# A change to a kernel

A Trainium2 kernel in raw Bass. Each change is traced through the code before it is run; then its result is given, and at the end why.

## The inputs

From the reference program:

~~~python
kernel_name = 'mk_xattn_seq_d4_seqx_r4_81c7d5'
~~~

The reference program's inputs, by name, type and shape:

~~~text
x: float32 [16, 256, 256]
ctx_1024: float32 [16, 77, 256]
itok_BxS2_4_31999: int32 [16, 77]
ctxb_2048x64: float32 [16, 77, 64]
L0_xattn_ln1_g: float32 [256]
L0_xattn_ln1_b: float32 [256]
L0_xattn_ln2_g: float32 [256]
L0_xattn_ln2_b: float32 [256]
L0_xattn_ln3_g: float32 [256]
L0_xattn_ln3_b: float32 [256]
L0_xattn_a1_wq: float32 [256, 256]
L0_xattn_a1_wk: float32 [256, 256]
L0_xattn_a1_wv: float32 [256, 256]
L0_xattn_a1_wo: float32 [256, 256]
L0_xattn_a1_bo: float32 [256]
L0_xattn_a2_wq: float32 [256, 256]
L0_xattn_a2_wk: float32 [256, 256]
L0_xattn_a2_wv: float32 [256, 256]
L0_xattn_a2_wo: float32 [256, 256]
L0_xattn_a2_bo: float32 [256]
L0_xattn_ff_w1: float32 [256, 2048]
L0_xattn_ff_b1: float32 [2048]
L0_xattn_ff_w2: float32 [1024, 256]
L0_xattn_ff_b2: float32 [256]
L0_xattn_d_q1: float32 [1]
L0_xattn_d_k1: float32 [1]
L0_xattn_d_v1: float32 [1]
L0_xattn_d_w1: float32 [1]
L0_xattn_d_q2: float32 [1]
L0_xattn_d_k2: float32 [1]
L0_xattn_d_v2: float32 [1]
L0_xattn_d_w2: float32 [1]
L1_xattn_sa_norm_w: float32 [256]
L1_xattn_sa_wq: float32 [256, 256]
L1_xattn_sa_wk: float32 [256, 256]
L1_xattn_sa_wv: float32 [256, 256]
L1_xattn_sa_wo: float32 [256, 256]
L1_xattn_ca_norm_w: float32 [256]
L1_xattn_ca_wq: float32 [256, 256]
L1_xattn_ca_wk: float32 [256, 256]
L1_xattn_ca_wv: float32 [256, 256]
L1_xattn_ca_wo: float32 [256, 256]
L1_xattn_mlp_norm_w: float32 [256]
L1_xattn_w_gate: float32 [256, 1024]
L1_xattn_w_up: float32 [256, 1024]
L1_xattn_w_down: float32 [1024, 256]
L2_xattn_A: float32 [64, 64]
L2_xattn_Bmat: float32 [256, 64]
L2_xattn_Cmat: float32 [64, 256]
L2_xattn_W_in: float32 [256, 256]
L2_xattn_b_in: float32 [256]
L2_xattn_W_qkv: float32 [768, 256]
L2_xattn_b_qkv: float32 [768]
L2_xattn_W_o: float32 [256, 256]
L2_xattn_b_o: float32 [256]
L2_xattn_W_prog: float32 [256, 64]
L2_xattn_b_prog: float32 [256]
L2_xattn_g1: float32 [256]
L2_xattn_beta1: float32 [256]
L2_xattn_g2: float32 [256]
L2_xattn_beta2: float32 [256]
L3_xattn_Wq: float32 [256, 256]
L3_xattn_Wkv: float32 [256, 512]
L3_xattn_Wfc: float32 [256, 256]
L3_xattn_bfc: float32 [256]
L3_xattn_gamma: float32 [256]
L3_xattn_beta: float32 [256]
~~~

## The kernel

This version passes the check below. Parts that the changes do not touch are left out, as marked.

~~~python
from contextlib import ExitStack
import concourse.bass as bass
import concourse.mybir as mybir
from concourse.alu_op_type import AluOpType as ALU
ACT = mybir.ActivationFunctionType
F32 = mybir.dt.float32
BF16 = mybir.dt.bfloat16
X = mybir.AxisListType.X
P = 128
BATCH, TOKENS, D = 16, 256, 256
CTX = 77
KT = D // P
TT = TOKENS // P
STREAMS = 3
LATE = 3
HID = 1024
MT = HID // P
STATE = 64
# ... lines 19 to 22 left out
HOP, DRAIN, SWITCH = 0.05, 0.15, 1.3
# ... lines 24 to 36 left out
        self.wq, self.wk, self.wv, self.wo, self.ln, self.next = wq, wk, wv, wo, ln, nxt
# ... lines 38 to 44 left out
ATTENTIONS = [
# ... lines 46 to 51 left out
A1, A2, SA, CA, MH = ATTENTIONS
# ... lines 53 to 55 left out
RESIDUAL_BIAS = {"ln1": "a1_bo", "ln2": "a2_bo", "ln3": "ff_b2", "lnq": "b_o", "lnu": "b_prog"}
BEFORE = {"ln2": "a1", "ln3": "a2", "sa_n": "geglu", "ca_n": "sa", "mlp_n": "ca", "lnq": "swiglu", "lnu": "mh"}
def table_of(task):
    engine, kind, what = task[0:3]
# ... lines 60 to 62 left out
def dense_of(task):
    _, kind, a, part, p = task
# ... lines 65 to 67 left out
    if kind in ("scores", "weigh"):
# ... lines 69 to 72 left out
def kind_of(task):
    engine, kind, a, _, _ = task
# ... lines 75 to 87 left out
class Plan:
    def __init__(self):
        self.us, self.after, self.fills, self.lag, self.nudges = {}, {}, {}, {}, ()
# ... lines 91 to 98 left out
        for t, before in self.after.items():
# ... lines 100 to 114 left out
        self.banks, self.prior = {}, {}
        at = {t: n for n, t in enumerate(sorted(self.us, key=lambda t: -rest[t]))}
# ... lines 117 to 165 left out
    def keep_busy(self, order):
        tasks = [("tensor", *t) for t in order["tensor"]]
        work = [(self.end[t] - self.us[t], self.end[t], dense_of(t)) for t in tasks]
        takers = {key: taker for t in tasks for key, _, taker in self.fills[t]}
        last, free, first, more = [None] * 8, 0.0, 0, []
        self.idle = {}
        for n, t in enumerate(tasks):
            start = work[n][0]
            while work[first][1] < free - WINDOW:
                first += 1
            more = [m for m in more if m[1] > free - WINDOW]
            when, bank = min((self.end[takers[last[b]]] + HOP if last[b] else 0.0, b) for b in range(8))
            begin = max(free, when)
            room = int(max(0.0, start - begin - SLACK) / FILL)
            if room:
                near = [w for w in work[first:n + 40] if w[0] < start + WINDOW] + more
                count = 0
                while count < room and self.least(near + [(begin, begin + count * FILL, count)], free, start) < ENOUGH:
                    count += 1
                if count:
                    self.idle[t] = bank, last[bank], count
                    more.append((begin, begin + count * FILL, count))
            for key, _, _ in self.fills[t]:
                for b in self.banks[key]:
                    last[b] = key
            free = work[n][1]
# ... lines 192 to 201 left out
def plan():
# ... lines 203 to 206 left out
    def norm(name, p, *before):
# ... lines 208 to 215 left out
        bias = work.add("pool", "bias", name, 0, p, 1.35, x, used) if name in RESIDUAL_BIAS else None
# ... lines 217 to 277 left out
        for half in range(a.halves):
# ... lines 279 to 311 left out
        before = list(before)
# ... lines 313 to 330 left out
    for p in range(BATCH):
# ... lines 332 to 351 left out
        h, bias = norm("lnu", p, x)
# ... lines 353 to 357 left out
def plan3():
    work = Plan()
    last = len(UNITS3) - 1
# ... lines 361 to 393 left out
PLAN, PLAN3 = plan(), plan3()
PLAN.nudges = NUDGES
ORDER, ORDER3 = PLAN.order(), PLAN3.order()
FF1, FF2 = 4096, 8192
class Signal:
    def __init__(self, nc, ctx, name, counts, by=1):
        self.sem, self.name = ctx.enter_context(nc.semaphore(name)), name
        self.counts = counts.setdefault(name, {})
        self.by, self.n = by, 0
    def next(self, key):
        self.n += 1
        self.counts[key] = self.n
        return self.sem, self.by
    def at(self, key):
        return self.sem, self.by * self.counts.get(key, 1)
class Banks:
    def __init__(self, nc, ctx, prefix, counts, psum, signals, work):
        self.full = ctx.enter_context(nc.semaphore(f"{prefix}full"))
        self.jobs = counts.setdefault(prefix + "banks", {})
        self.releases = counts.setdefault(prefix + "releases", {})
        self.work, self.psum, self.signals, self.n = work, psum, signals, 0
    def tile(self, key):
        return self.psum[:, self.work.banks[key][0], :]
# ... lines 417 to 423 left out
    def at(self, key):
        return self.full, self.jobs.get(key, 1)
# ... lines 426 to 428 left out
    def release(self, key):
        name, result = self.releases.get(key, (None, None))
        return name and self.signals[name].at(result)
    def freed_by(self, key):
        return [(self.signals[self.releases[k][0]], self.releases[k][1]) for k in self.work.prior[key] if k in self.releases]
def bcast(ap, shape):
    return ap.broadcast_to(shape)
def build(nc, t, counts):
    with ExitStack() as ctx:
        def sb(name, shape, dt=F32):
            return ctx.enter_context(nc.sbuf_tensor(name, shape, dt))
        signals = {}
        def sig(name, by=1):
            signals[name] = Signal(nc, ctx, name, counts, by)
            return signals[name]
        psum = ctx.enter_context(nc.psum_tensor("psum", [P, 8, 512], F32))
# ... lines 445 to 454 left out
        half = sb("half", [P, 4])
        wb = sb("wb", [P, KT, STATE])
        bb = sb("bb", [STATE, 1])
        a_pad = sb("a_pad", [P, P])
        cw = sb("cw", [P, D])
        pm = sb("pm", [P, BATCH])
# ... lines 461 to 466 left out
        work_ = [sb(f"work{p}", [P, 6144]) for p in range(STREAMS)] * BATCH
# ... lines 468 to 481 left out
        free0 = w[0]
        S = free0[:, 0:4096].rearrange("p (b t) -> p b t", b=BATCH)
        G = free0[:, 4096:8192].rearrange("p (b t) -> p b t", b=BATCH)
# ... lines 485 to 490 left out
        def kB(a, p):
            first, size = (0, KT * TOKENS) if a is A1 else (768, KT * CTX)
# ... lines 493 to 501 left out
        def uT(p):
            return work_[p][0:STATE, 512:768]
# ... lines 504 to 542 left out
        setup_in = ctx.enter_context(nc.semaphore("setup_in"))
        w1_in = ctx.enter_context(nc.semaphore("w1_in"))
        w2_in = ctx.enter_context(nc.semaphore("w2_in"))
        w0_in = [ctx.enter_context(nc.semaphore(f"w0_in{n}")) for n in range(3)]
        consts = ctx.enter_context(nc.semaphore("consts"))
        cmask = ctx.enter_context(nc.semaphore("cmask"))
        setup_v = ctx.enter_context(nc.semaphore("setup_v"))
# ... lines 550 to 555 stand in the diff
        c_loaded = [sig(f"c_loaded{p}", 16) for p in range(STREAMS)]
        r_stored = [sig(f"r_stored{p}", 16) for p in range(STREAMS)]
        turned = [sig(f"turned{n}", 16) for n in range(STREAMS * HELD)]
        u_stored = [sig(f"u_stored{p}", 16) for p in range(STREAMS)]
# ... lines 560 to 590 left out
        def take_bank(eng, banks, key, *needs):
# ... lines 592 to 595 left out
            for need, needed in needs:
                if need in freed and need.counts[freed[need]] > need.counts.get(needed, 0):
                    continue
                freed.pop(need, None)
# ... lines 600 to 605 stand in the diff
                eng.dma_start(cols[:, :], t["cols"]).then_inc(setup_in, 16)
                eng.dma_start(scal[:, :], t["scalars"].partition_broadcast(P)).then_inc(setup_in, 16)
                eng.dma_start(rows[:, :, :], t["rows"].partition_broadcast(P)).then_inc(setup_in, 16)
                eng.dma_start(area(0, 1024, 640), t["w_drive"]).then_inc(setup_in, 16)
                eng.wait_ge(cmask, 2)
                eng.dma_start(a_pad[0:STATE, 0:STATE], t["AT"]).then_inc(setup_in, 16)
                eng.dma_start(cw[:, :], t["cw"]).then_inc(setup_in, 16)
# ... lines 613 to 615 left out
                ctx_all = t["ctx"]
                def load(what, n, b):
# ... lines 618 to 621 left out
                    elif what == "ctx":
# ... lines 623 to 626 left out
                    else:
                        if b >= STREAMS:
                            eng.wait_ge(*r_stored[b % STREAMS].at(b - STREAMS))
                        eng.dma_start(x_res[b][:, :, :], x_all[b]).then_inc(*x_loaded[b % STREAMS].next(b))
                def turn(a, part, p):
# ... lines 632 to 640 left out
                    if a is A1:
                        dst = ptb(p)[:, 8 * i:8 * i + 8, tile * P:(tile + 1) * P]
                    else:
                        dst = ptb2(p)[:, 16 * ft + 8 * i:16 * ft + 8 * i + 8, :]
                    eng.dma_start(dst, rounded_part(a, u, i, p), transpose=True).then_inc(*turned[part_slot(u, i, p)].next((a.name, u, i, p)))
# ... lines 646 to 651 stand in the diff
                eng.memset(ident[:, :], 0.0).then_inc(cmask, 1)
                eng.memset(identb[:, :], 0.0).then_inc(cmask, 1)
                eng.memset(mask16[:, :], 1.0).then_inc(cmask, 1)
                eng.memset(onesp[:, :], 1.0).then_inc(cmask, 1)
                eng.memset(half[:, :], -0.5).then_inc(consts, 1)
# ... lines 657 to 688 left out
                def bias(name, n, p):
# ... lines 690 to 692 left out
                def spread(a, what, p):
                    if what == "q":
                        if a is A1 and p >= STREAMS:
                            eng.wait_ge(*u_stored[p % STREAMS].at(p - STREAMS))
                        eng.sem_inc(passed, 1)
                        eng.wait_ge(*q_ready_v.at((a.name, p)))
                        eng.tensor_scalar(qB(p), temp("q", p), -MAGIC, 1.0, ALU.add, ALU.mult).then_inc(*qB_ready.next((a.name, p)))
# ... lines 700 to 703 left out
                    else:
                        src = kc[:, p % STREAMS, :, :].rearrange("p a b -> p (a b)")
                        if p >= STREAMS:
                            eng.wait_ge(*banks.at(("s", A2.name, len(A2.units) - 1, 1, p - STREAMS)))
# ... lines 708 to 711 left out
                def probs(a, part, p):
# ... lines 713 to 715 left out
                    eng.tensor_tensor(e, e, bcast(rsum[:, stat(p, u, i), :].unsqueeze(2), [P, 8, CTX]), ALU.mult) \
                        .then_inc(*probs_ready_p.next((a.name, u, i, p)))
                def round_off(a, part, p):
# ... lines 719 to 721 left out
                    eng.tensor_scalar(e, e, 1.0, MAGIC, ALU.mult, ALU.add).then_inc(*even.next((a.name, u, i, p)))
# ... lines 723 to 725 left out
                    eng.tensor_scalar(rounded_part(a, u, i, p), e, -MAGIC, 1.0, ALU.add, ALU.mult) \
                        .then_inc(*probs_ready_p.next((a.name, u, i, p)))
                def whole(a, part, p):
# ... lines 729 to 732 left out
                    eng.tensor_scalar(rounded_part(a, u, i, p).rearrange("p (c n) -> p c n", n=P)[:, :, 0:CTX],
                                      e_part(a, u, i, p).rearrange("p (c n) -> p c n", n=CTX), -MAGIC, 1.0, ALU.add, ALU.mult) \
                        .then_inc(*whole_ready.next((a.name, u, i, p)))
# ... lines 736 to 741 stand in the diff
                wd = area(0, 1024, 640)
                for m in range(KT):
                    for k in range(KT):
                        eng.matmul(psum[:, 0, m * STATE:(m + 1) * STATE], wd[:, k * D + m * P:k * D + (m + 1) * P],
                                   wd[:, 512 + k * STATE:512 + (k + 1) * STATE], start=(k == 0), stop=(k == KT - 1))
                for k in range(KT):
                    mm = eng.matmul(psum[0:STATE, 1, 0:1], wd[:, 512 + k * STATE:512 + (k + 1) * STATE],
# ... lines 749 to 826 left out
                def soft_scores(a, part, p):
                    half, tile, i = part
# ... lines 829 to 858 left out
                def scores_t(a, part, p):
                    half, kt, i = part
# ... lines 861 to 935 left out
                def down(name, n, p):
                    w2 = w[0 if name == "geglu" else 1][:, FF2:FF2 + 2048].rearrange("p (m n) -> p m n", m=MT)
# ... lines 938 to 946 left out
                def drive(a, n, p):
                    key = ("u", p)
                    ready(key, (hT_ready, ("lnu", p)))
                    for k in range(KT):
                        mm = eng.matmul(banks.tile(key)[0:STATE, 0:TOKENS], wb[:, k, :], hT[p][:, k, :],
                                        start=(k == 0), stop=(k == KT - 1))
                    mm.then_inc(*banks.filled(key))
                steps = {"norm": norm, "context_keys": context_keys, "context_values": context_values, "keys": keys,
# ... lines 955 to 968 stand in the diff
                eng.wait_ge(setup_in, 96)
                eng.wait_ge(setup_t, 1)
                eng.tensor_copy(wb[:, :, :].rearrange("p a b -> p (a b)"), psum[:, 0, 0:KT * STATE]).then_inc(setup_v, 1)
                eng.reciprocal(qs[:, :, 0:4], scal[:, :].rearrange("p (a c) -> p a c", a=2)).then_inc(setup_v, 1)
                sv = scal[:, :].rearrange("p (a c) -> p a c", a=2)
                eng.tensor_tensor(qs[:, :, 4:5], sv[:, :, 0:1], sv[:, :, 1:2], ALU.mult).then_inc(setup_v, 1)
                eng.tensor_tensor(qs[:, :, 5:6], sv[:, :, 2:3], sv[:, :, 3:4], ALU.mult).then_inc(setup_v, 1)
                eng.wait_ge(setup_v, 4)
                eng.tensor_scalar(qs[:, :, 4:5], qs[:, :, 4:5], float(A1.dh) ** -0.5, None, ALU.mult).then_inc(setup_v, 1)
                eng.wait_ge(cmask, 8)
                eng.wait_ge(consts, 3)
                for j in range(2):
                    eng.reduce_sum(par[:, j:j + 1], mask16[:, j::2], X).then_inc(setup_v, 1)
                    eng.reduce_sum(par[:, 4 + j:5 + j], ident[:, 16 * (1 - j)::32], X).then_inc(setup_v, 1)
                eng.wait_ge(setup_v, 9)
                eng.tensor_scalar(par[:, 2:4], par[:, 0:2], float(SA.dh) ** -0.5, None, ALU.mult).then_inc(setup_v, 1)
                eng.tensor_copy(sel[:, :], bcast(par[:, 5:6], [P, CTX])).then_inc(setup_v, 1)
                eng.wait_ge(setup_v, 11)
                def norm_tiles(name, p):
                    if name == "lnc":
                        return STREAMS + p % STREAMS, CTX, 1, ctok[p][:, :].unsqueeze(1), ctok[p][:, :].unsqueeze(1)
                    src = x_res[p]
                    return p % STREAMS, P, TT, src[:, :, :], xhat[p][:, :, :]
                def moments_of(name, _, p):
                    q, n, tt, src, dst = norm_tiles(name, p)
# ... lines 994 to 1013 left out
                def normalise(name, _, p):
                    q, n, tt, src, dst = norm_tiles(name, p)
# ... lines 1016 to 1061 left out
                def maxima(a, u, p):
# ... lines 1063 to 1072 left out
                    eng.tensor_reduce(m, s, X, ALU.max, negate=True).then_inc(*norm_step.next(("max", a.name, u, i, p)))
                    eng.wait_ge(*norm_step.at(("max", a.name, u, i, p)))
                    if a is A1:
                        eng.scalar_tensor_tensor(out=nbias[:, r, 0:4], in0=m, scalar=qs[:, ATTENTIONS.index(a), 4:5],
                                                 in1=onesp[:, 0:4], op0=ALU.mult, op1=ALU.mult).then_inc(*max_ready.next(("max", a.name, u, i, p)))
# ... lines 1078 to 1083 left out
                def soft_maxima(a, part, p):
                    half, tile, i = part
# ... lines 1086 to 1102 left out
                def shift(a, half, p):
                    key = ("t", a.name, half, p)
                    eng.wait_ge(*banks.at(key))
                    if a is MH:
                        eng.tensor_copy(tn(p).rearrange("p f t -> p (f t)"), banks.tile(key)) \
                            .then_inc(*banks.released(key, shifted, (a.name, half, p)))
                        return
                    for j in range(2):
                        eng.scalar_tensor_tensor(out=qx(p)[:, j, half, :], in0=banks.tile(key)[:, 0:TOKENS],
                                                 scalar=par[:, 4 + j:5 + j], in1=qx(p)[:, j, half, :],
                                                 op0=ALU.mult, op1=ALU.add) \
                            .then_inc(*banks.released(key, shifted, (a.name, half, p) if j else (a.name, half, p, 0)))
                def outputs(a, ft, p):
                    key = ("o", a.name, ft, p)
                    eng.wait_ge(*banks.at(key))
                    if a is MH:
# ... lines 1119 to 1123 left out
                        eng.transpose(rc(p)[:, ft, :], bcast(few.unsqueeze(2), [P, 8, 32])).then_inc(*rc_ready.next((a.name, ft, p)))
# ... lines 1125 to 1143 left out
                def probs(a, part, p):
# ... lines 1145 to 1178 left out
                def hidden(name, m, p):
                    key = ("f", name, m, p)
                    eng.wait_ge(*gate_ready.at((name, m, p)))
                    if name == "geglu":
                        ins = eng.scalar_tensor_tensor(out=actT(p)[:, m, :], in0=banks.tile(key)[:, 0:TOKENS],
                                                       scalar=cols[:, FFB + m:FFB + m + 1], in1=gate(m, p),
                                                       op0=ALU.add, op1=ALU.mult)
                    else:
                        eng.scalar_tensor_tensor(out=gate(m, p), in0=gate(m, p), scalar=1.0, in1=banks.tile(key)[:, 0:TOKENS],
                                                 op0=ALU.add, op1=ALU.mult).then_inc(*gated.next((name, m, p)))
                        eng.wait_ge(*gated.at((name, m, p)))
                        ins = eng.scalar_tensor_tensor(out=actT(p)[:, m, :], in0=gate(m, p), scalar=0.5,
                                                       in1=banks.tile(key)[:, TOKENS:2 * TOKENS], op0=ALU.mult, op1=ALU.mult)
                    ins.then_inc(*banks.released(key, act_ready, (name, m, p)))
                steps = {"moments": moments_of, "normalise": normalise, "context_keys": context_keys,
                         "context_values": context_values, "keys": keys, "queries": queries, "values": values,
                         "maxima": maxima, "shift": shift, "probs": probs, "round": round_off, "outputs": outputs,
# ... lines 1196 to 1201 stand in the diff
                eng.wait_ge(w0_in[0], 16)
                for n, (a, b) in enumerate(((2048, 4096), (4096, 10240))):
                    eng.dma_start(w[0][:, a:b], t["w_l0"][:, a:b]).then_inc(w0_in[n + 1], 16)
# ... lines 1205 to 1207 left out
                eng.activation(bb[:, :], psum[0:STATE, 1, 0:1], ACT.Copy).then_inc(setup_a, 1)
# ... lines 1209 to 1212 left out
                def norm(name, n, p):
# ... lines 1214 to 1220 left out
                    for ft in range(KT):
                        dst = ctxT[:, p % STREAMS, ft, :] if name == "lnc" else hT[p][:, ft, :]
                        eng.activation(dst, banks.tile(key)[:, ft * n:(ft + 1) * n], ACT.Identity,
                                       bias=col(b, ft) if b else 0.0, scale=col(g, ft)) \
# ... lines 1225 to 1246 left out
                def context_keys(a, n, p):
# ... lines 1248 to 1262 left out
                    eng.wait_ge(*kbd_ready.at((A2.name, p)))
# ... lines 1264 to 1266 left out
                def context_values(a, n, p):
# ... lines 1268 to 1273 left out
                    eng.wait_ge(*v_ready_v.at((A2.name, p)))
# ... lines 1275 to 1277 left out
                def keys(a, n, p):
# ... lines 1279 to 1283 left out
                    for j in range(2):
                        eng.activation(kx(a, p)[:, j, :, :].rearrange("p f t -> p (f t)"), banks.tile(key), ACT.Identity,
                                       bias=par[:, 4 + j:5 + j], scale=par[:, j:j + 1]) \
                            .then_inc(*banks.released(key, kT_ready, (a.name, p) if j else (a.name, p, 0)))
                def queries(a, n, p):
# ... lines 1289 to 1293 left out
                    for j in range(2):
                        if a is MH:
                            ins = eng.activation(qT(p)[:, j, :], banks.tile(key)[:, j * TOKENS:(j + 1) * TOKENS], ACT.Identity,
                                                 bias=bqs[:, j:j + 1], scale=float(a.dh) ** -0.5)
# ... lines 1298 to 1315 left out
                def exps(a, u, p):
# ... lines 1317 to 1329 left out
                    for h in range(4):
                        ins = eng.activation(e[:, h * TOKENS:(h + 1) * TOKENS], s[:, h, :], ACT.Exp,
                                             bias=nbias[:, r, h:h + 1], scale=qs[:, ATTENTIONS.index(a), 4:5],
                                             accum_out=sums[:, r, h:h + 1])
                    ins.then_inc(*banks.released(key, exp_done, (a.name, u, i, p)))
                def soft_exps(a, part, p):
                    half, kt, i = part
# ... lines 1337 to 1345 left out
                    eng.activation(pt(n, p)[0:a.kp, :], banks.pair(key)[0:a.kp, :, :].rearrange("p r n -> p (r n)"), ACT.Exp) \
                        .then_inc(*banks.released(key, exp_done, (a.name, half, kt, i, p)))
                def outputs(a, ft, p):
                    key = ("o", a.name, ft, p)
                    eng.wait_ge(*banks.at(key))
                    eng.activation(oT[p][:, ft, :], banks.tile(key)[:, 0:TOKENS], ACT.Identity,
                                   scale=qs[:, ATTENTIONS.index(a), 5:6]) \
                        .then_inc(*banks.released(key, oT_ready, (a.name, ft, p)))
                def hidden(name, m, p):
# ... lines 1355 to 1358 left out
                    if name == "geglu":
                        c = FFB + MT + m
                        ins = eng.activation(gate(m, p), banks.tile(key)[:, TOKENS:2 * TOKENS], ACT.Gelu,
                                             bias=cols[:, c:c + 1])
                    else:
                        ins = eng.activation(gate(m, p), banks.tile(key)[:, 0:TOKENS], ACT.Tanh, scale=0.5)
                    ins.then_inc(*gate_ready.next((name, m, p)))
# ... lines 1366 to 1376 stand in the diff
                res_all = t["res"].rearrange("s b p t d -> (s b) p t d")
                steps = {"norm": norm, "squares": squares_of, "normalise": normalise,
                         "context_keys": context_keys, "context_values": context_values, "keys": keys,
                         "queries": queries, "values": values, "exps": exps, "outputs": outputs,
# ... lines 1381 to 1401 stand in the diff
        kv_in = ctx.enter_context(nc.semaphore("kv_in"))
        kv_full = ctx.enter_context(nc.semaphore("kv_full"))
        kv_taken = ctx.enter_context(nc.semaphore("kv_taken"))
        spare = w[1][:, :]
        def rows_at(n):
            return spare[:, n * TT * D:(n + 1) * TT * D].rearrange("p (t d) -> p t d", t=TT)
        res_in, dec, decb, yhat = ([rows_at(n + k) for k in range(LATE)] * BATCH for n in range(0, 4 * LATE, LATE))
        result = [tiles(area(p, 4096, TT * D), TT) for p in range(LATE)] * BATCH
# ... lines 1410 to 1416 stand in the diff
        kx3 = [k.rearrange("p (j f n) -> p j f n", j=2, f=KT) for k in kx3]
        v3 = [area(n % LATE, 4608 + n // LATE * 256, 256) for n in range(BATCH)]
        wq3, wk3, wv3, wo3 = (w3[:, n * 512:(n + 1) * 512].rearrange("p (k n) -> p k n", k=KT) for n in range(4))
        last3 = len(UNITS3) - 1
        def pt3(b):
# ... lines 1422 to 1427 stand in the diff
        def slot3(u, b):
            return b % LATE * HELD + u % HELD
# ... lines 1430 to 1457 stand in the diff
                        eng.tensor_scalar(kx3[b][:, j, :, :].rearrange("p f n -> p (f n)"), psum[:, 1, 0:KT * CTX], par[:, j:j + 1], None, ALU.mult)
                    eng.tensor_copy(v3[b][0:CTX, :], psum[0:CTX, 1, D:2 * D]).then_inc(kv_taken, 1)
# ... lines 1460 to 1473 stand in the diff
                               stop=True, skip_group_check=True).then_inc(ag_done, 1)
                def idle(bank):
                    eng.matmul(psum[:, bank, 0:BESIDE], beside[:, 0:P], beside[:, 0:BESIDE], start=True, stop=True)
                def keys_of(b, ft):
                    if not b and not ft:
                        eng.wait_ge(kv_in, 16 * BATCH)
# ... lines 1480 to 1482 left out
                    for k in range(KT):
                        eng.matmul(psum[:, 1, ft * CTX:(ft + 1) * CTX], wk3[:, k, ft * P:(ft + 1) * P], ctx3[b][:, k, :],
                                   start=(k == 0), stop=(k == KT - 1))
                def values_of(b, k):
                    mm = eng.matmul(psum[0:CTX, 1, D:2 * D], ctx3[b][:, k, :], wv3[:, k, :], start=(k == 0), stop=(k == KT - 1))
                    if k == KT - 1:
# ... lines 1489 to 1496 stand in the diff
                    elif piece < KT:
                        keys_of(b, piece)
                    else:
                        values_of(b, piece - KT)
            @block.scalar
            def _(eng):
                eng.wait_ge(au_done, 1)
                def step(n):
                    eng.activation(G[0:STATE, :, n + 1], z[0:STATE, n, :], ACT.Silu) \
                        .then_inc(g_ready, 1)
                step(0)
                for n in range(1, TOKENS - 1):
# ... lines 1509 to 1515 stand in the diff
        decT_ready, q3_ready = sig("decT_ready"), sig("q3_ready")
# ... lines 1517 to 1531 stand in the diff
                eng.wait_ge(late_in, 32)
                def state_of(_, n, b):
                    if b >= LATE:
                        eng.wait_ge(*banks3.at(("dec", b - LATE)))
                    at = b
                    eng.tensor_tensor(state[b], S[:, at, :], G[:, at, :], ALU.add).then_inc(*state_ready.next(b))
                def with_bias(_, n, b):
                    eng.wait_ge(*dec_ready.at(b))
                    if b >= LATE:
                        eng.wait_ge(*yhat_ready.at(b - LATE))
                    eng.tensor_tensor(decb[b], dec[b], bcast(rows3[:, 0:1, :], [P, TT, D]), ALU.add) \
                        .then_inc(*decb_ready.next(b))
                def rstds(_, n, b):
                    p = b % LATE
                    eng.wait_ge(*moments3.at(("ms", b)))
                    eng.tensor_tensor(rstd[p][:, :], ms[p][:, :], half[:, 0:TT], ALU.pow).then_inc(*rstd3.next(b))
                def gamma(_, n, b):
# ... lines 1549 to 1551 left out
                    eng.tensor_tensor(result[b], yhat[b], bcast(rows3[:, 1:2, :], [P, TT, D]), ALU.mult) \
# ... lines 1553 to 1561 left out
            def _(eng):
# ... lines 1563 to 1565 left out
                def columns(key, wt, src, n, *needs):
# ... lines 1567 to 1571 left out
                    mm.then_inc(*banks3.filled(key))
                def decoded(_, n, b):
# ... lines 1574 to 1578 left out
                    mm.then_inc(*banks3.filled(key))
                def turn(_, n, b):
# ... lines 1581 to 1586 left out
                    mm.then_inc(*banks3.filled(key))
                def queries(_, n, b):
                    columns(("q", b), wq3, lambda k: hT[b % LATE][:, k, :], TOKENS, (decT_ready, b))
                def scores(_, u, b):
# ... lines 1591 to 1593 left out
                    for j in range(2):
                        for r in range(2):
                            g = slice(64 * i + 32 * r, 64 * i + 32 * r + 32)
                            mm = eng.matmul(banks3.pair(key)[0:CTX, r, j * TOKENS:(j + 1) * TOKENS], kx3[b][g, j, ft, :],
                                            qT3(b)[g, ft, :], start=True, stop=True)
                    mm.then_inc(*banks3.filled(key))
                def weigh(_, ft, b):
                    key = ("o", ft, b)
                    ready(key, (v_scaled, (UNITS3.index((ft, 1)), b)))
                    for h in range(2):
                        for c in range(4):
                            n = ft * 8 + 2 * c + h
                            mm = eng.matmul(banks3.tile(key)[32 * c:32 * c + 32, 0:TOKENS], vs[b][0:CTX, n, 16 - 16 * h:48 - 16 * h],
                                            pt3(b)[0:CTX, n, :], start=(h == 0), stop=(h == 1))
                    mm.then_inc(*banks3.filled(key))
                def out(_, n, b):
                    key = ("y", b)
                    ready(key, (o3_ready, (KT - 1, b)))
                    for tt in range(TT):
                        for k in range(KT):
                            mm = eng.matmul(banks3.tile(key)[:, tt * D:(tt + 1) * D], oT[b % LATE][:, k, tt * P:(tt + 1) * P],
                                            wo3[:, k, :], start=(k == 0), stop=(k == KT - 1))
                    mm.then_inc(*banks3.filled(key))
# ... lines 1617 to 1622 stand in the diff
                def decoded(_, n, b):
                    key = ("dec", b)
                    eng.wait_ge(*r3_loaded[b % LATE].at(b))
                    eng.wait_ge(*banks3.at(key))
                    if b >= LATE:
                        eng.wait_ge(*banks3.at(("decT", b - LATE)))
                    if b >= LATE:
                        eng.wait_ge(*decb_ready.at(b - LATE))
                    eng.tensor_tensor(dec[b].rearrange("p a b -> p (a b)"), res_in[b].rearrange("p a b -> p (a b)"),
                                      banks3.tile(key), ALU.add).then_inc(*banks3.released(key, dec_ready, b))
                def turn(_, n, b):
                    key = ("decT", b)
                    eng.wait_ge(*banks3.at(key))
                    if b >= LATE:
                        eng.wait_ge(*banks3.at(("q", b - LATE)))
                    eng.tensor_copy(hT[b % LATE][:, :, :].rearrange("p a b -> p (a b)"), banks3.tile(key)) \
                        .then_inc(*banks3.released(key, decT_ready, b))
                def maxima(_, u, b):
                    key, r = ("s", u, b), slot3(u, b)
                    eng.wait_ge(*banks3.at(key))
                    eng.tensor_reduce(nmax[0:CTX, r, 0:4], banks3.pair(key)[0:CTX].rearrange("p r (j n) -> p (r j) n", j=2),
                                      X, ALU.max, negate=True).then_inc(*max3_ready.next((u, b)))
                def scale(_, u, b):
# ... lines 1646 to 1650 left out
                    if i == 0:
                        if b >= LATE:
                            eng.wait_ge(*banks3.at(("o", ft, b - LATE)))
# ... lines 1654 to 1656 left out
                def residual(_, n, b):
                    key = ("y", b)
                    eng.wait_ge(*banks3.at(key))
                    eng.wait_ge(*decb_ready.at(b))
                    y = decb[b].rearrange("p a b -> p (a b)")
                    eng.tensor_tensor(y, y, banks3.tile(key), ALU.add).then_inc(*banks3.released(key, y_ready, b))
# ... lines 1663 to 1688 left out
            def _(eng):
                out_all = by_round(t["out"])
                eng.wait_ge(blank, LATE)
                def queries(_, n, b):
                    key = ("q", b)
                    eng.wait_ge(*banks3.at(key))
                    if b >= LATE:
                        eng.wait_ge(*banks3.at(("s", last3, b - LATE)))
                    for ft in range(KT):
                        eng.activation(qT3(b)[:, ft, :], banks3.tile(key)[:, ft * TOKENS:(ft + 1) * TOKENS], ACT.Copy,
                                       scale=0.25).then_inc(*banks3.released(key, q3_ready, (b, ft)))
                def exps(_, u, b):
                    ft, i = UNITS3[u]
                    r, key, h = slot3(u, b), ("s", u, b), heads3(u)
                    if i == 0:
                        if b >= LATE:
                            eng.wait_ge(*banks3.at(("o", ft, b - LATE)))
                    eng.wait_ge(*max3_ready.at((u, b)))
                    s_ = banks3.pair(key)[0:CTX].rearrange("p r (j n) -> p (r j) n", j=2)
                    for n in range(4):
                        ins = eng.activation(pt3(b)[0:CTX, h + n, :], s_[:, n, :], ACT.Exp,
                                             bias=nmax[0:CTX, r, n:n + 1], accum_out=sums[0:CTX, r, n:n + 1])
                    ins.then_inc(*banks3.released(key, exp3_done, (u, b)))
                def outputs(_, ft, b):
                    key = ("o", ft, b)
                    eng.wait_ge(*banks3.at(key))
                    if b >= LATE:
                        eng.wait_ge(*banks3.at(("y", b - LATE)))
                    eng.activation(oT[b % LATE][:, ft, :], banks3.tile(key)[:, 0:TOKENS], ACT.Copy) \
                        .then_inc(*banks3.released(key, o3_ready, (ft, b)))
# ... lines 1719 to 1763 left out
def kernel(**inputs):
# ... lines 1765 to 1768 left out
    def program(counts):
        nc = bacc.Bacc("TRN2", target_bir_lowering=False, num_devices=1, dynamic_dma_scratch_size=1024)
        t = {n[3:]: nc.dram_tensor(n, a.shape, F32, kind="ExternalInput").ap() for n, a in arrays.items()}
        t["res"] = nc.dram_tensor("res", (BATCH // 2, 2, P, TT, D), F32).ap()
        t["drive"] = nc.dram_tensor("drive", (BATCH // 2, 2, STATE, TOKENS), F32).ap()
# ... lines 1774 to 1782 left out
~~~

## The check

Each version is built for the chip and then run in the instruction-level simulator with its race detector on. The run must end, and the outputs must be finite and agree with the reference within bounds. A version can fail by a data race, a semaphore race, a deadlock, NaN or inf, wrong values, a read of memory that it has not written, or a refusal by the build. The simulator fills memory that was never written with NaN and refuses most reads of bytes that still belong to an earlier tile.

## Change 1, to the kernel above

~~~diff
--- before.py
+++ after.py
@@ -550,6 +550,11 @@
         setup_t = ctx.enter_context(nc.semaphore("setup_t"))
         setup_a = ctx.enter_context(nc.semaphore("setup_a"))
         passed = ctx.enter_context(nc.semaphore("passed"))
+        drive_in = ctx.enter_context(nc.semaphore("drive_in"))
+        probs_in = ctx.enter_context(nc.semaphore("probs_in"))
+        mean_step = ctx.enter_context(nc.semaphore("mean_step"))
+        zeroed = ctx.enter_context(nc.semaphore("zeroed"))
+        ctx_probs = free0[STATE:P, 0:BATCH * CTX].rearrange("p (b c) -> p b c", b=BATCH)
         banks = Banks(nc, ctx, "", counts, psum, signals, PLAN)
         x_loaded = [sig(f"x_loaded{p}", 16) for p in range(STREAMS)]
         tok_loaded = [sig(f"tok_loaded{p}", 16) for p in range(STREAMS)]
@@ -600,6 +605,11 @@
                 eng.wait_ge(*need.at(needed))
             for signal, result in freed.items():
                 eng.wait_ge(*signal.at(result))
+        def keep_busy(eng, banks, bank, last, count):
+            if last and banks.release(last):
+                eng.wait_ge(*banks.release(last))
+            for _ in range(count):
+                eng.matmul(psum[:, bank, 0:TOKENS], cw[:, 0:P], cw[:, 0:TOKENS], start=True, stop=True)
         with nc.Block() as block:
             @block.sync
             def _(eng):
@@ -646,6 +656,11 @@
                 steps = {"load": load, "turn": turn}
                 for kind, a, n, p in ORDER["sync"]:
                     steps[kind](a, n, p)
+                eng.wait_ge(*banks.at(("y", A2.name, BATCH - 1)))
+                eng.dma_start(ctx_probs, t["probsT"]).then_inc(probs_in, 16)
+                for p in range(BATCH - 1 - STREAMS, BATCH - 1):
+                    eng.wait_ge(*u_stored[p % STREAMS].at(p))
+                eng.dma_start(S[0:STATE, 0:BATCH - 1, :], t["drive"].rearrange("s p k t -> k (s p) t")[:, 0:BATCH - 1, :]).then_inc(drive_in, 16)
             @block.gpsimd
             def _(eng):
                 eng.memset(a_pad[:, :], 0.0).then_inc(cmask, 1)
@@ -736,6 +751,8 @@
                 steps = {"whole": whole, "rstd": rstds, "bias": bias, "zeros": zeros, "spread": spread, "probs": probs, "round": round_off}
                 for kind, a, n, p in ORDER["pool"]:
                     steps[kind](a, n, p)
+                eng.wait_ge(*banks.at(("y", "geglu", BATCH - 1)))
+                eng.memset(G[:, :, :], 0.0).then_inc(zeroed, 1)
             @block.tensor
             def _(eng):
                 eng.wait_ge(setup_in, 96)
@@ -955,14 +972,9 @@
                          "queries": queries, "values": values, "scores": scores, "turn_max": turn_max,
                          "scores_t": scores_t, "weigh": weigh,
                          "out": out, "hidden": hidden, "down": down, "drive": drive}
-                def keep_busy(bank, last, count):
-                    if last and banks.release(last):
-                        eng.wait_ge(*banks.release(last))
-                    for _ in range(count):
-                        eng.matmul(psum[:, bank, 0:TOKENS], w[0][:, 0:P], w[0][:, 0:TOKENS], start=True, stop=True)
                 for kind, a, n, p in ORDER["tensor"]:
                     if ("tensor", kind, a, n, p) in PLAN.idle:
-                        keep_busy(*PLAN.idle["tensor", kind, a, n, p])
+                        keep_busy(eng, banks, *PLAN.idle["tensor", kind, a, n, p])
                     steps[kind](a, n, p)
             @block.vector
             def _(eng):
@@ -1196,6 +1208,12 @@
                          "residual": residual, "hidden": hidden}
                 for kind, a, n, p in ORDER["vector"]:
                     steps[kind](a, n, p)
+                eng.wait_ge(probs_in, 16)
+                eng.reduce_sum(pm[STATE:P, :], ctx_probs, X).then_inc(mean_step, 1)
+                eng.wait_ge(mean_step, 1)
+                eng.tensor_scalar(pm[STATE:P, :], pm[STATE:P, :], 1.0 / CTX, None, ALU.mult).then_inc(mean_step, 1)
+                eng.wait_ge(mean_step, 2)
+                eng.tensor_copy(S[STATE:P, :, :], bcast(pm[STATE:P, :].unsqueeze(2), [STATE, BATCH, TOKENS])).then_inc(mean_step, 1)
             @block.scalar
             def _(eng):
                 eng.wait_ge(setup_in, 96)
@@ -1366,11 +1384,13 @@
                 def drive(a, n, p):
                     key = ("u", p)
                     eng.wait_ge(*banks.at(key))
-                    eng.activation(uT(p), banks.tile(key)[0:STATE, 0:TOKENS], ACT.Identity, bias=bb[:, 0:1]) \
+                    dst = S[0:STATE, p, :] if p == BATCH - 1 else uT(p)
+                    eng.activation(dst, banks.tile(key)[0:STATE, 0:TOKENS], ACT.Identity, bias=bb[:, 0:1]) \
                         .then_inc(*banks.released(key, uT_ready, p))
                 def store(a, n, p):
                     eng.wait_ge(*uT_ready.at(p))
-                    eng.dma_start(drive_all[p], uT(p)).then_inc(*u_stored[p % STREAMS].next(p))
+                    if p < BATCH - 1:
+                        eng.dma_start(drive_all[p], uT(p)).then_inc(*u_stored[p % STREAMS].next(p))
                     eng.wait_ge(*bias_added.at(("lnu", p)))
                     eng.dma_start(res_all[p], x_res[p][:, :, :]).then_inc(*r_stored[p % STREAMS].next(p))
                 drive_all = t["drive"].rearrange("s b p t -> (s b) p t")
@@ -1381,21 +1401,12 @@
                          "hidden": hidden, "drive": drive, "store": store}
                 for kind, a, n, p in ORDER["scalar"]:
                     steps[kind](a, n, p)
-                for p in range(BATCH - STREAMS, BATCH):
-                    eng.wait_ge(*r_stored[p % STREAMS].at(p))
-                    eng.wait_ge(*u_stored[p % STREAMS].at(p))
-        drive_in = ctx.enter_context(nc.semaphore("drive_in"))
-        probs_in = ctx.enter_context(nc.semaphore("probs_in"))
         late_in = ctx.enter_context(nc.semaphore("late_in"))
-        zeroed = ctx.enter_context(nc.semaphore("zeroed"))
         blank = ctx.enter_context(nc.semaphore("blank"))
-        mean_step = ctx.enter_context(nc.semaphore("mean_step"))
-        probs_spread = ctx.enter_context(nc.semaphore("probs_spread"))
         au_done = ctx.enter_context(nc.semaphore("au_done"))
         ag_done = ctx.enter_context(nc.semaphore("ag_done"))
         g_ready = ctx.enter_context(nc.semaphore("g_ready"))
         z = psum[:, :, :].rearrange("p a (t b) -> p (a t) b", b=BATCH)
-        probs = work_[0][STATE:P, 0:BATCH * CTX].rearrange("p (b c) -> p b c", b=BATCH)
         CHUNK = 512 // BATCH
         BESIDE = 208
         BEGIN, EVERY = 2 * CHUNK, 11
@@ -1410,7 +1421,7 @@
         state = [spare[:, 6144 + n * 256:6400 + n * 256] for n in range(LATE)] * BATCH
         vs = [spare[:, 6912 + n * 768:7680 + n * 768].rearrange("p (h d) -> p h d", h=16) for n in range(LATE)] * BATCH
         beside = spare[:, 9728:9984]
-        ctx3 = [spare[:, n * KT * CTX:(n + 1) * KT * CTX].rearrange("p (k c) -> p k c", k=KT) for n in range(BATCH)]
+        ctx3 = [spare[:, 1536 + n * KT * CTX:1536 + (n + 1) * KT * CTX].rearrange("p (k c) -> p k c", k=KT) for n in range(BATCH)]
         kx3 = [w[2][:, n * 308:(n + 1) * 308] for n in range(6)]
         kx3 += [vpad[p][:, :, :, :].rearrange("p k h d -> p (k h d)")[:, n * 308:(n + 1) * 308] for p in range(LATE) for n in range(3)]
         kx3 += [kcx[p][:, :, :, :].rearrange("p j f n -> p (j f n)") for p in range(1)]
@@ -1422,6 +1433,9 @@
             return tiles(area(b % LATE, 0, 4096), 16)
         def qT3(b):
             return x_res[b % LATE]
+        r3_loaded = [sig(f"r3_loaded{p}", 16) for p in range(LATE)]
+        def by_round(a):
+            return a.rearrange("s b p t d -> (s b) p t d")
         def heads3(u):
             ft, i = UNITS3[u]
             return ft * 8 + 4 * i
@@ -1430,28 +1444,20 @@
         with nc.Block() as block:
             @block.sync
             def _(eng):
-                eng.dma_start(probs, t["probsT"]).then_inc(probs_in, 16)
-                eng.dma_start(S[0:STATE, :, :], t["drive"].rearrange("s p k t -> k (s p) t")).then_inc(drive_in, 16)
                 eng.dma_start(w3, t["w_l3"]).then_inc(late_in, 16)
                 eng.dma_start(rows3, t["rows3"].partition_broadcast(P)).then_inc(late_in, 16)
                 for b in range(BATCH):
                     eng.dma_start(ctx3[b].rearrange("p k c -> p (k c)"), t["ctxT"][b]).then_inc(kv_in, 16)
+                for p in range(BATCH - STREAMS, BATCH):
+                    eng.wait_ge(*r_stored[p % STREAMS].at(p))
+                for b in range(LATE):
+                    eng.dma_start(res_in[b], by_round(t["res"])[b]).then_inc(*r3_loaded[b].next(b))
             @block.gpsimd
             def _(eng):
                 for p in range(LATE):
                     eng.memset(vs[p], 0.0).then_inc(blank, 1)
-                eng.wait_ge(blank, LATE)
-                eng.memset(G[STATE:P, :, :], 0.0).then_inc(zeroed, 1)
             @block.vector
             def _(eng):
-                eng.wait_ge(probs_in, 16)
-                eng.reduce_sum(pm[STATE:P, :], probs, X).then_inc(mean_step, 1)
-                eng.wait_ge(mean_step, 1)
-                eng.tensor_scalar(pm[STATE:P, :], pm[STATE:P, :], 1.0 / CTX, None, ALU.mult).then_inc(mean_step, 1)
-                eng.wait_ge(mean_step, 2)
-                eng.tensor_copy(S[STATE:P, :, :], bcast(pm[STATE:P, :].unsqueeze(2), [STATE, BATCH, TOKENS])) \
-                    .then_inc(probs_spread, 1)
-                eng.memset(G[0:STATE, :, 0:1], 0.0).then_inc(zeroed, 1)
                 for b in range(BATCH):
                     eng.wait_ge(kv_full, b + 1)
                     for j in range(2):
@@ -1460,14 +1466,15 @@
             @block.tensor
             def _(eng):
                 eng.wait_ge(drive_in, 16)
-                eng.wait_ge(probs_spread, 1)
+                eng.wait_ge(mean_step, 3)
+                eng.wait_ge(zeroed, 1)
                 last = TOKENS // CHUNK - 1
-                def preload(c):
-                    eng.matmul(psum[:, c, :], a_pad[:, :], S[:, :, c * CHUNK:(c + 1) * CHUNK].rearrange("p b t -> p t b"),
-                               start=True, stop=True).then_inc(au_done, 1)
-                for c in range(last):
-                    preload(c)
-                eng.wait_ge(zeroed, 2)
+                def preload(c, half):
+                    first = c * CHUNK + half * CHUNK // 2
+                    eng.matmul(psum[:, c, half * TOKENS:(half + 1) * TOKENS], a_pad[:, :],
+                               S[:, :, first:first + CHUNK // 2].rearrange("p b t -> p t b"), start=True, stop=True).then_inc(au_done, 1)
+                preload(0, 0)
+                preload(0, 1)
                 def step(n):
                     eng.wait_ge(g_ready, n)
                     eng.matmul(z[0:STATE, n, :], a_pad[:, 0:STATE], G[:, :, n], start=False,
@@ -1489,8 +1496,12 @@
                         mm.then_inc(kv_full, 1)
                 for n in range(1, TOKENS - 1):
                     if n == CHUNK + 1:
-                        preload(last)
+                        preload(last, 0)
+                        preload(last, 1)
                     step(n)
+                    if n < 2 * last - 1:
+                        preload(*divmod(n + 1, 2))
+                        continue
                     b, piece = divmod(n - BEGIN, EVERY)
                     if n < BEGIN or b >= BATCH or piece >= 2 * KT:
                         idle(0 if n > CHUNK else last)
@@ -1509,7 +1520,6 @@
                     eng.wait_ge(ag_done, n)
                     step(n)
         banks3 = Banks(nc, ctx, "late_", counts, psum, signals, PLAN3)
-        r3_loaded = [sig(f"r3_loaded{p}", 16) for p in range(LATE)]
         stored = [sig(f"stored{p}", 16) for p in range(LATE)]
         state_ready = sig("state_ready")
         dec_ready, decb_ready = sig("dec_ready"), sig("decb_ready")
@@ -1517,15 +1527,12 @@
         max3_ready, exp3_done, den3, v_scaled = sig("max3_ready"), sig("exp3_done"), sig("den3"), sig("v_scaled")
         o3_ready, y_ready = sig("o3_ready"), sig("y_ready")
         moments3, rstd3, yhat_ready, out_step = sig("moments3"), sig("rstd3"), sig("yhat_ready"), sig("out_step")
-        def by_round(a):
-            return a.rearrange("s b p t d -> (s b) p t d")
         with nc.Block() as block:
             @block.sync
             def _(eng):
                 res_all = by_round(t["res"])
-                for b in range(BATCH):
-                    if b >= LATE:
-                        eng.wait_ge(*dec_ready.at(b - LATE))
+                for b in range(LATE, BATCH):
+                    eng.wait_ge(*dec_ready.at(b - LATE))
                     eng.dma_start(res_in[b], res_all[b]).then_inc(*r3_loaded[b % LATE].next(b))
             @block.gpsimd
             def _(eng):
@@ -1617,6 +1624,8 @@
                 steps = {"dec": decoded, "turn": turn, "queries": queries,
                          "scores": scores, "weigh": weigh, "out": out}
                 for kind, a, n, b in ORDER3["tensor"]:
+                    if ("tensor", kind, a, n, b) in PLAN3.idle:
+                        keep_busy(eng, banks3, *PLAN3.idle["tensor", kind, a, n, b])
                     steps[kind](a, n, b)
             @block.vector
             def _(eng):
~~~

### Trace

1. The diff, hunk by hunk:
 - Semaphores `drive_in`, `probs_in`, `mean_step`, `zeroed` move up. `ctx_probs` becomes `free0[64:128, 0:1232]`.
 - `keep_busy` becomes shared and multiplies `cw` instead of `w[0][:, 0:256]`.
 - Sync in block 1 loads `ctx_probs`, then drive rows 0..14 into `S[0:64]`.
 - Pool in block 1 zeroes all of `G`. Vector in block 1 makes the means and fills `S[64:128]`.
 - Scalar writes drive 15 straight into `S[0:64, 15, :]`, stores drives 0..14 only, and loses its final waits.
 - `ctx3` moves by 1536 columns. `res_in` 0..2 load in block 2.
 - `preload` is split into two halves per bank and interleaved with the steps.
 - The late sync loop starts at `LATE`. Late `keep_busy` is added.

2. `cw` for the idle matmuls: who writes it? Sync issues six setup DMAs (cols, scal, rows, area, a_pad, cw), 6*16 = 96, and tensor begins with `eng.wait_ge(setup_in, 96)`. `cw` is [128, 256] F32, so `cw[:, 0:P]` and `cw[:, 0:TOKENS]` fit. This also removes an idle read of `w[0][:, 0:256]` that would have met the new writes into `S`.

3. Early writes into `w[0]`. `S` is columns 0..4095 and `G` is 4096..8191; `FF1 = 4096` and `FF2 = 8192` put the geglu weights from 4096 up. Sync waits `banks.at(("y", A2.name, BATCH - 1))` before the probs load, and pool waits for `("y", "geglu", 15)` before its memset. That no earlier stream still has such work later in the tensor queue, and the exact key in `down`, depend on left-out lines. Printed names agree with the keys.

4. Means: `ctx_probs` covers the same bytes as part of `S[64:128]`. The reduce waits `probs_in` 16, the scale waits `mean_step` 1, and the spreading copy waits 2. The copy therefore overwrites the probabilities only after the reduce completes. Tensor waits `mean_step` 3 in block 2.

5. Drive: sync waits for u_stored of p = 12, 13, 14, which are slots 0, 1, 2. Slot 0 carries p = 0, 3, 6, 9, 12, and p = 15 no longer increments it, so the full 80 means all five landed. The DMA writes batches 0..14 and scalar writes batch 15: disjoint bytes. `drive_in` 16 guards the first reader. The pool wait on u_stored reaches at most `p - STREAMS` = 12, so no wait is left without an increment.

6. Removed final waits: u_stored and r_stored at p = 13..15. The first is replaced in block 1 by sync (12..14; 15 has no store). The r_stored waits move to sync in block 2 before `res_in` is loaded, and `x_res` is next written as `qT3` in block 3. No gap there.

7. `ctx3`: 16 * 154 = 2464, so 1536..4000. `res_in` holds 0..1536 and does not meet it; `dec` and `decb` lie over it but are written in block 3. `vs` starts at 6912 and `beside` at 9728. These are disjoint. Late loads: block 2 gives b = 0..2, and block 3 gives 3..15 behind `dec_ready.at(b - LATE)`.

8. `G` zeroing: one memset of all 128 partitions, `zeroed` reaches 1 and tensor waits 1. Scalar writes `G[0:64, :, n + 1]` in block 2 only.

9. Preload trips: CHUNK = 32, last = 7. Before the loop, (0,0) and (0,1). n = 1 gives divmod(2,2) = (1,0); n = 2 gives (1,1); n = 12 gives (6,1); n = 13 stops since 13 < 13 is false. At n = 33, (7,0) and (7,1). Bank 1 is first stepped at n = 32 and bank 7 at n = 224, so every half exists in time. Each half writes 16 tokens * 16 batches = 256 columns, `half * TOKENS`, matching the layout of `z`.

10. Does the accumulation survive the split? Both halves use `start=True` into the same bank and all four quadrants. The Trainium skill's PSUM page states that a first matmul clears the written-bits over the whole 2 KiB bank on the quadrants it writes, whichever bytes it writes, and leaves the data. After (0,0), columns 0..255 hold the drive term with bits set. After (0,1), columns 256..511 have bits set, but the bits of columns 0..255 are clear.

11. Then `step(1)` runs `eng.matmul(z[0:STATE, n, :], a_pad[:, 0:STATE], G[:, :, n], start=False, ...)` on columns 16..31 of bank 0. The bit is clear, so it overwrites: z becomes A·G alone and loses A·S. In n = 16..31 the bits are set and it adds correctly. A middle trip, n = 100: bank 3, offset 4, first half, overwritten. n = 224..239 in bank 7 likewise. Token 0 is only read, so it keeps its data. The old single 512-column matmul left every bit of the bank set, so all steps added.

12. Can anything set those bits again? Between the second half and the steps, banks 1..6 receive nothing; the idle matmuls on bank 7 precede its preloads, and idle on bank 0 starts after n = 32. `keys_of` and `values_of` touch bank 1 from n = 64, past its steps. Nothing restores them. About half the recurrence lacks its drive and feeds the next G, then `state`, finite but different.

13. Ordering of bank 0: scalar waits only `eng.wait_ge(au_done, 1)`, which (0,0) already meets, then reads `z[0:STATE, 0, :]`. Matmul (0,1) may still be writing bank 0, quadrants 0 and 1, at other columns. The PSUM page counts that as a collision even at disjoint columns. The bytes do not overlap, so a byte-level detector would not see it; it also depends on timing.

14. Whether `PLAN3.idle` is set depends on left-out `order` lines; `PLAN.idle` comes from the same class.

15. Ranking: the cleared written-bits occur on every schedule and should give finite wrong states. The bank 0 overlap comes earlier but is schedule-dependent and touches no common bytes. The forecast is wrong values, with a bank conflict as the alternative. A pass would need the lost drive to fall inside the bounds.

Verdict before the run: it gives wrong values (chance of passing: 22 in 100).

### Result

The version failed with a data race.

~~~text
PsumBankConflict: PSUM bank conflict (core 0): Activation READ(psum) and the earlier PE WRITE(psum) both use PSUM bank 0, partitions 0-31, and nothing orders them: the earlier instruction is PE instruction #8891 and engine Activation is only synchronized with PE instructions through #8890.
Prior Instruction I-26171 :  PE Matmult out=[dt.float32@psum_set+256:[[4096, 128], [1, 256]]] in=[dt.float32@w_l0_set+16:[[10240, 128], [1, 16], [256, 16]], dt.float32@a_pad_set:[[128, 128], [1, 128]]] start_tensor_calc=True stop_tensor_calc=True tile_size=(128, 128) tile_position=(0, 0)  update:S[au_done]++1
Current Instruction I-26988 : ACT Activation wait:S[au_done]>=1 out=[dt.float32@w_l0_set+4097:[[10240, 64], [256, 16]]] in=[dt.float32@psum_set:[[4096, 64], [1, 16]], 0, 1, 0] func=ActivationFunctionType.Silu  update:S[g_ready]++1
~~~

## Trying a fix

Step 13 found this: PE #8891 is `preload(0, 1)`, writing from column 256, while the Silu waits `au_done` 1, reached at #8890. It must wait for 2. Steps 10-11's cleared written-bits stand behind it: the second half must not start anew, so both are mended.

~~~diff
--- before.py
+++ after.py
@@ -1473,5 +1473,6 @@
                     first = c * CHUNK + half * CHUNK // 2
                     eng.matmul(psum[:, c, half * TOKENS:(half + 1) * TOKENS], a_pad[:, :],
-                               S[:, :, first:first + CHUNK // 2].rearrange("p b t -> p t b"), start=True, stop=True).then_inc(au_done, 1)
+                               S[:, :, first:first + CHUNK // 2].rearrange("p b t -> p t b"), start=(half == 0),
+                               stop=True, skip_group_check=True).then_inc(au_done, 1)
                 preload(0, 0)
                 preload(0, 1)
@@ -1512,5 +1513,5 @@
             @block.scalar
             def _(eng):
-                eng.wait_ge(au_done, 1)
+                eng.wait_ge(au_done, 2)
                 def step(n):
                     eng.activation(G[0:STATE, :, n + 1], z[0:STATE, n, :], ACT.Silu) \
~~~

Count 2 orders the Silu after both halves of bank 0; later increments follow on the same engine. Half 0 clears the whole bank, so half 1 overwrites clear columns and leaves every bit set for the steps. `skip_group_check=True` follows the printed `step`, whose writes also lack a start; values are still compared. The remaining risk is a later fault in the early loads or the late idle matmuls, resting partly on left-out lines. Chance of passing: 82 in 100.

The patched version passed the check.

The run confirms that the two edits together pass; neither was run alone, and the patched version was not run on a chip. The patch cures the fault with a real order and lets the second half fill columns without clearing the first half's bits. It gives up only the overlap of the first Silu with bank 0's second half. Whether `skip_group_check=True` was needed was not tested.

## Why change 1 failed

Two engines' accesses to one PSUM bank and quadrant need an order even at disjoint columns. The rule comes from the message and agrees with the Trainium skill's PSUM page, by which colliding reads mostly return wrong data. Before the split, one 512-column matmul was bank 0's only preload, so a count of 1 covered the bank. A chip would be harmed whenever the two overlap in time, which nothing prevents (not run).

The trace in hindsight. Step 13 found the exact pair and cited the bank rule, then dismissed it with "so a byte-level detector would not see it; it also depends on timing". That the detector compares bytes was assumed. The check counts a PSUM bank conflict as a data race, and the race is decided by missing order: a wait of 1 against two increments, visible in the printed lines without any timing. Step 15 repeated the error by ranking it as schedule-dependent, although the unordered pair stands at token 0, before any `step(1)`.

Steps 10 to 12 hold by the PSUM page: the second `start=True` clears the first half's bits, so tokens 1..15 of bank 0 and the first 16 tokens of every later bank lose the drive. Whether that fault alone gives wrong values was not run. The counts in steps 7 and 9 recount correctly.

To carry over. When one PSUM-filling matmul is split into several that each increment the same semaphore, raise the wait of a consumer on another engine to cover each of those writes into a bank and quadrant that it touches, even at columns it does not read, unless another order already keeps the write before or after it. Check also that no piece clears written-bits that an earlier piece set, if later matmuls accumulate there.
